# A change to a kernel

A Trainium2 kernel in raw Bass. Each change is traced through the code before it is run; then its result is given, and at the end why.

## The inputs

From the reference program:

~~~python
kernel_name = 'mk_dlrm_tower_d1_rec_r8_0ae9fb'
~~~

The reference program's inputs, by name, type and shape:

~~~text
dense_ctx: float32 [1024, 16]
ids: int32 [1024, 39]
tbl_0: float32 [12500, 16]
tbl_1: float32 [12500, 16]
tbl_2: float32 [1000, 16]
tbl_3: float32 [1000, 16]
tbl_4: float32 [12500, 16]
tbl_5: float32 [1250, 16]
tbl_6: float32 [125000, 16]
tbl_7: float32 [1250, 16]
tbl_8: float32 [1250, 16]
tbl_9: float32 [12500, 16]
tbl_10: float32 [1250, 16]
tbl_11: float32 [125000, 16]
tbl_12: float32 [125000, 16]
tbl_13: float32 [1000, 16]
tbl_14: float32 [12500, 16]
tbl_15: float32 [1250, 16]
tbl_16: float32 [1000, 16]
tbl_17: float32 [12500, 16]
tbl_18: float32 [1000, 16]
tbl_19: float32 [1250, 16]
tbl_20: float32 [12500, 16]
tbl_21: float32 [125000, 16]
tbl_22: float32 [1000, 16]
tbl_23: float32 [1000, 16]
tbl_24: float32 [125000, 16]
tbl_25: float32 [1250, 16]
tbl_26: float32 [125000, 16]
tbl_27: float32 [125000, 16]
tbl_28: float32 [1000, 16]
tbl_29: float32 [12500, 16]
tbl_30: float32 [12500, 16]
tbl_31: float32 [12500, 16]
tbl_32: float32 [1000, 16]
tbl_33: float32 [125000, 16]
tbl_34: float32 [12500, 16]
tbl_35: float32 [1000, 16]
tbl_36: float32 [12500, 16]
tbl_37: float32 [12500, 16]
tbl_38: float32 [12500, 16]
W_top1: float32 [400, 512]
b_top1: float32 [512]
W_top2: float32 [512, 256]
b_top2: float32 [256]
W_top3: float32 [256, 1]
L0_rec_W0: float32 [128, 1521]
L0_rec_b0: float32 [128]
L0_rec_W1: float32 [128, 4992]
L0_rec_b1: float32 [128]
L0_rec_W2: float32 [128, 4992]
L0_rec_b2: float32 [128]
~~~

## The kernel

This version passes the check below. Parts that the changes do not touch are left out, as marked.

~~~python
import concourse.bass as bass
from concourse import mybir
from contextlib import ExitStack
FIELDS, D, H = 39, 16, 128
P = 128
TABLES = FIELDS
def build_tower(nc, dense_ctx, ids, tables, W_top1, b_top1, W_top2, b_top2, W_top3, W0, b0, W1, b1, W2, b2, out):
    f32, f32r, i32 = mybir.dt.float32, mybir.dt.float32r, mybir.dt.int32
    ALU = mybir.AluOpType
    ACT = mybir.ActivationFunctionType
    AX = mybir.AxisListType
    BATCH = ids.shape[0]
    CHUNKS = BATCH // P
    COLS = D * P
    HALF = COLS // 2
    SHIFTS = FIELDS // 2 + 1
    WRAPPED = FIELDS + SHIFTS - 1
    TURNED = max(WRAPPED, P // 2 + 1)
    PER_TILE = P // FIELDS
    PAIR_TILES = -(-SHIFTS // PER_TILE)
    SHIFTS_OF = [min(PER_TILE, SHIFTS - PER_TILE * t) for t in range(PAIR_TILES)]
    ROWS_OF = [n * FIELDS for n in SHIFTS_OF]
    FIRST_SLOTS = 4
    BANK = 512
    GROUP = BANK // H
    GROUPS = -(-FIELDS // GROUP)
    TILES = 2 * PAIR_TILES
# ... lines 28 to 38 stand in the diff
                  for d in range(D)]
    DVE_BEFORE = [[sum(WIDTH[:g]) - ACT_BEFORE[d][g] for g in range(GROUPS + 1)] for d in range(D)]
    TERMS = [ACT_BEFORE[d][GROUPS] + 2 for d in range(D)]
# ... lines 42 to 49 left out
    def summed(c, d, fields):
        if d < 0:
            c, d = c - 1, d + D
# ... lines 53 to 59 stand in the diff
    Y_SLICE, Y_AT = 5, 7
    COPY_SLICE, CUR_FROM, MOVE_SLICE = 2, 4, 5
    X0T_SLICES = (6, 7)
    G_FIRST = 8
# ... lines 64 to 75 left out
    L0_AT = [(1, 2) if d == D - 1 else (3, 5) for d in range(D)]
    X1_HI_AT = {1: (6, 7), 0: (15, 4)}
    X1_LO_AT = {1: (7, 1), 0: (15, 6)}
# ... lines 79 to 91 stand in the diff
    with ctx:
        def sb(name, shape, dt=f32):
            return ctx.enter_context(nc.sbuf_tensor(name, shape, dt))
        def sem(name):
            return ctx.enter_context(nc.semaphore(name))
        w1_hi = sb("w1_hi", [P, FIELDS * H], f32r)
        w1_lo = sb("w1_lo", [P, FIELDS * H], f32r)
# ... lines 99 to 105 stand in the diff
        btop2 = sb("btop2", [P, M2 // P])
        b0_col = sb("b0_col", [P, 1])
        b2_col = sb("b2_col", [P, 1])
# ... lines 109 to 111 left out
        ident = sb("ident", [P, P])
        own = sb("own", [P, SAMPLES_PER_G])
        ids_sb = sb("ids_sb", [P, CHUNKS, FIELDS], i32)
        idx = sb("idx", [P, FIELDS], i32)
# ... lines 116 to 123 stand in the diff
        pairs_lo = sb("pairs_lo", [PER_TILE * FIELDS, 2, HALF], f32r)
        x1_hi = sb("x1_hi", [P, COLS], f32r)
        x1_lo = sb("x1_lo", [P, COLS], f32r)
# ... lines 127 to 141 stand in the diff
        w0_raw = x2_r[:, :, :].rearrange("p g h -> p (g h)")[:, 0:FIELDS * FIELDS]
        more_pairs = x2_r[:, :, :].rearrange("p (s g) h -> p s (g h)", s=2)[0:PER_TILE * FIELDS, :, :]
        v_raw = x2_s[:, :, :].rearrange("p d h -> p (d h)")[:, 0:SHIFTS * FIELDS]
        ring = ctx.enter_context(nc.psum_tensor("ring", [P, RING, BANK], f32))
        l0_ps = ctx.enter_context(nc.psum_tensor("l0_ps", [P, HALF], f32))
        side = ctx.enter_context(nc.psum_tensor("side", [P, 2, BANK], f32))
# ... lines 148 to 154 left out
                    loads(chunk, s) + SLOT_BEFORE[i] + 16 * SHIFTS_OF[TILE[i][1]])
        def loads(chunk, s):
# ... lines 157 to 163 stand in the diff
            sem("consts_made"), sem("zeroed"), sem("own_made"), sem("e_cleared"))
        bias_sums, v_made = sem("bias_sums"), sem("v_made")
# ... lines 166 to 172 stand in the diff
        x1_hi_ready, x1_lo_ready, z0_summed, z0_ready = (
            sem("x1_hi_ready"), sem("x1_lo_ready"), sem("z0_summed"), sem("z0_ready"))
        y_group, act_group, dve_unit = sem("y_group"), sem("act_group"), sem("dve_unit")
        x2_done = sem("x2_done")
# ... lines 177 to 183 stand in the diff
        block = ctx.enter_context(nc.Block())
        def twos(ap):
# ... lines 186 to 201 stand in the diff
            step(CHUNKS + 1, 1, layer1=False, following=False, previous=False, mlp=True, gathers=False)
        def halves(c, layer1, following):
            return [(1, c)] * layer1 + [(0, c + 1)] * following
# ... lines 205 to 208 left out
        def _(sp):
            sp.dma_start(ids_sb[:, :, :], ids.rearrange("(c p) f -> p c f", p=P)).then_inc(ids_in, 16)
            sp.dma_start(w0_raw, W0).then_inc(w0_in, 16)
            sp.dma_start(w12_raw, W1).then_inc(w1_in, 16)
            col = lambda a: a.rearrange("(p o) -> p o", o=1)
# ... lines 214 to 221 stand in the diff
                sp.dma_start(btop1[:, :], b_top1.rearrange("(t p) -> p t", p=P)).then_inc(top_in, 16)
                sp.dma_start(btop2[:, :], b_top2.rearrange("(t p) -> p t", p=P)).then_inc(top_in, 16)
            sp.wait_ge(setup_ps, SETUP - SETUP_W2)
            sp.dma_start(w12_raw, W2).then_inc(w2_in, 16)
            def step(c, odd, layer1, following, previous, mlp, gathers):
                def pair_tile(chunk, i):
# ... lines 228 to 234 left out
                    for n in range(SHIFTS_OF[t]):
                        s = PER_TILE * t + n
                        sp.dma_start(products[n * FIELDS:(n + 1) * FIELDS, :],
                                     x0_t[s:s + FIELDS, half * HALF:(half + 1) * HALF]).then_inc(loaded, 16)
                def rep(chunk, half):
                    after(sp, x0t_ready, 4 * chunk + 2 * half + 2)
                    after(sp, pair_made, PAIR_TILES * (2 * chunk + half))
                    for n in range(PER_TILE):
                        sp.dma_start(x0_rep[n * FIELDS:(n + 1) * FIELDS, :],
                                     x0_t[0:FIELDS, half * HALF:(half + 1) * HALF]).then_inc(rep_in, 16)
                def x2_write(chunk, q):
                    n = D // QUARTERS
# ... lines 247 to 272 stand in the diff
                    if layer1:
                        rep(c + 1, 0)
# ... lines 275 to 280 left out
                    rep(c + 1, 1)
                    pair_tile(c + 1, PAIR_TILES)
# ... lines 283 to 296 stand in the diff
                nc.gpsimd.indirect_dma_start(
                    e_in[:, f, :], None, tables[f], bass.IndirectOffsetOnAxis(ap=idx[:, f:f + 1], axis=0)
                ).then_inc(gathered, 16)
            pool.wait_ge(ids_in, 16)
            nc.gpsimd.tensor_copy(idx[:, :], ids_sb[:, 0, :]).then_inc(idx_ready, 1)
            nc.gpsimd.memset(ident[:, :], 0.0).then_inc(zeroed, 1)
# ... lines 303 to 309 stand in the diff
            def step(c, odd, layer1, following, previous, mlp, gathers):
                def next_index():
# ... lines 312 to 315 left out
                def multiply_pairs(chunk, i):
                    half, t = TILE[i]
                    n = TILES * chunk + i
                    rows = ROWS_OF[t]
# ... lines 320 to 324 left out
                    nc.gpsimd.tensor_tensor(products[0:rows, :], x0_rep[0:rows, :], products[0:rows, :],
                                            ALU.mult).then_inc(pair_made, 1)
                def lower_pairs(chunk, i):
                    n = TILES * chunk + i
                    rows = ROWS_OF[TILE[i][1]]
                    if isinstance(chunk, int) and chunk == 0 and i == PAIR_TILES + 1:
                        pool.wait_ge(pair_lo, n)
                    after(pool, pair_hi, n + 1)
                    after(pool, pair_used, n - 1)
# ... lines 334 to 357 stand in the diff
                    if gathers and d == INDEX_SLICE - 1:
                        next_index()
                    if gathers and d >= INDEX_SLICE:
# ... lines 361 to 366 left out
        def _(act):
            def setup_copy(batch, dst, rows, width):
                act.wait_ge(setup_ps, batch + 1)
                nc.scalar.activation(dst, ring[0:rows, batch % RING, 0:width], ACT.Copy).then_inc(setup_hi, 1)
            batch = 0
            for q in range(SETUP_V):
                act.wait_ge(setup_ps, batch + 1)
                for i, t in enumerate(range(4 * q, min(4 * q + 4, PAIR_TILES))):
                    rows = ROWS_OF[t]
                    last = nc.scalar.activation(v_hi[0:rows, t, :], ring[0:rows, batch % RING, i * H:(i + 1) * H],
                                                ACT.Copy)
                last.then_inc(setup_hi, 1)
# ... lines 379 to 384 left out
            def step(c, odd, layer1, following, previous, mlp, gathers):
# ... lines 386 to 390 left out
                def move_x0(d):
                    if following and d == MOVE_SLICE:
# ... lines 393 to 395 left out
                        if layer1:
                            act.wait_ge(dve_unit, summed(c, CUR_FROM, 0))
                        nc.scalar.activation(e_mid[:, 0:FIELDS, :], e_in[:, :, :], ACT.Copy)
                        nc.scalar.activation(e_mid[:, FIELDS:WRAPPED, :], e_in[:, 0:WRAPPED - FIELDS, :],
# ... lines 400 to 406 stand in the diff
                        chunk, i = made
                        n = TILES * chunk + i
                        rows = ROWS_OF[TILE[i][1]]
                        after(act, pair_made, n + 1)
                        after(act, pair_used, n - 1)
# ... lines 412 to 423 stand in the diff
                    if following and e in X0T_SLICES:
                        for q in range(2 * X0T_SLICES.index(e), 2 * X0T_SLICES.index(e) + 2):
                            after(act, x0t_ps, 4 * (c + 1) + q + 1)
                            for s in range(2):
# ... lines 428 to 447 stand in the diff
                                             bias=b2_sum[:, 0:1]).then_inc(z2_ready, 1)
                    if mlp and e == DENSE_SLICE:
                        after(act, dense_ps, c - 1)
                        nc.scalar.activation(dense_t, side[0:DENSE, 1, 0:P], ACT.Copy).then_inc(dense_ready, 1)
                    if mlp and e == H1_SLICE:
                        after(act, h1_ps, c - 1)
                        for m in range(M1 // P):
                            last = nc.scalar.activation(h1_sb[:, m, :], side[:, 1, m * P:(m + 1) * P], ACT.Relu,
                                                        bias=btop1[:, m:m + 1])
                        last.then_inc(h1_ready, 1)
                    if mlp and e == H2_SLICE:
                        after(act, h2_ps, c - 1)
                        for m in range(M2 // P):
                            last = nc.scalar.activation(h2_sb[:, m, :], side[:, 0, m * P:(m + 1) * P], ACT.Relu,
                                                        bias=btop2[:, m:m + 1])
                        last.then_inc(h2_ready, 1)
                    if mlp and e == Y_SLICE:
                        after(act, y_ps, c - 1)
                        nc.scalar.activation(y_sb[:, bass.ds(c - 2, 1)], side[:, 1, 0:1], ACT.Copy).then_inc(y_ready, 1)
                for d in range(D):
                    if not layer1:
                        move_x0(d)
                        side_work(d)
                        if following and d == X0T_SLICES[0] + 1:
                            act.wait_ge(x0t_ready, 2)
                            for n in range(PER_TILE):
                                act.dma_start(x0_rep[n * FIELDS:(n + 1) * FIELDS, :],
                                              x0_t[0:FIELDS, 0:HALF]).then_inc(rep_in, 16)
# ... lines 476 to 480 left out
                    n = D * c + d
                    if d == 0:
# ... lines 483 to 489 stand in the diff
                            side_work(d)
                        for half, chunk in halves(c, layer1, following):
# ... lines 492 to 500 left out
                        for i in range(WIDTH[g]):
                            j = GROUP * g + i
# ... lines 503 to 509 stand in the diff
            act.wait_ge(top_in, 96)
            steps(act, step)
        @block.vector
        def _(dve):
            dve.wait_ge(w0_in, 16)
            nc.vector.tensor_copy(v_raw[:, 0:FIELDS], w0_raw[:, 0:FIELDS * FIELDS:FIELDS + 1])
            for s in range(1, SHIFTS):
                for i0, i1, a, b in ((0, FIELDS - s, s, FIELDS * s),
# ... lines 518 to 522 left out
                    last = nc.vector.tensor_tensor(
# ... lines 524 to 526 left out
            last.then_inc(v_made, 1)
            dve.wait_ge(small_in, 48)
# ... lines 529 to 540 stand in the diff
                    dve.wait_ge(setup_hi, t // 4 + 1)
                last = nc.vector.tensor_tensor(v_lo[0:rows, t, :], ring[0:rows, t // 4, t % 4 * H:(t % 4 + 1) * H],
                                               v_hi[0:rows, t, :].bitcast(f32), ALU.subtract)
                if t % 4 == 3 or t == PAIR_TILES - 1:
                    last.then_inc(setup_lo, 1)
# ... lines 546 to 552 left out
            def step(c, odd, layer1, following, previous, mlp, gathers):
# ... lines 554 to 559 left out
                def z0_half(chunk, half, slot):
# ... lines 561 to 563 left out
                    nc.vector.tensor_reduce(dst, l0_ps[:, :].rearrange("p (d b) -> p b d", b=P),
                                            AX.X, ALU.add).then_inc(z0_summed, 1)
# ... lines 566 to 569 left out
                def first_pairs(d, g):
                    made = tile_made(c, d, layer1, following)
                    made_at, lo_at = (8, 9) if d == D - 1 else (MADE_MID, LO_MID)
                    if made and g in (made_at, lo_at):
# ... lines 574 to 576 left out
                        rows = ROWS_OF[t]
                        products, loaded, count = pair_slot(chunk, i)
                        if g == made_at:
                            after(dve, rep_in, 16 * PER_TILE * (2 * chunk + half + 1))
                            after(dve, loaded, count)
                            nc.vector.tensor_tensor(products[0:rows, :], x0_rep[0:rows, :], products[0:rows, :],
                                                    ALU.mult).then_inc(pair_made, 1)
# ... lines 584 to 589 left out
                def sum_terms(e, part):
                    d = e % D
                    if part == 0:
                        after(dve, act_group, scaled(c, e, GROUPS - 1))
                        after(dve, dve_unit, summed(c, e, DVE_BEFORE[d][GROUPS]))
# ... lines 595 to 601 stand in the diff
                        twos(x2_s[:, d % X2_SLOTS, h]),
                        terms[:, d % 2, a, 0:TERMS[d], :].rearrange("p a t b -> p a b t"), AX.X, ALU.add)
                    if part == SUM_PARTS - 1:
                        last.then_inc(x2_done, 1)
                def side_work(d, g):
                    for half, chunk in halves(c, layer1, following):
                        if (d, g) == X1_LO_AT[half]:
                            x1_lower(chunk, half)
                        if (d, g) == Z0_AT[half]:
                            z0_half(chunk, half, odd)
                    if not layer1:
# ... lines 613 to 619 stand in the diff
                        dve.wait_ge(e_cur_ready, c + 1)
# ... lines 621 to 623 left out
                    for g in range(GROUPS):
# ... lines 625 to 630 left out
                        for i in range(WIDTH[g]):
                            j = GROUP * g + i
# ... lines 633 to 647 stand in the diff
                        if d or previous:
# ... lines 649 to 655 left out
        def _(pe):
# ... lines 657 to 662 left out
            for q in range(SETUP_V):
                bank_free(batch)
                for i, t in enumerate(range(4 * q, min(4 * q + 4, PAIR_TILES))):
                    x = PER_TILE * FIELDS * t
                    rows = ROWS_OF[t]
                    last = nc.tensor.transpose(ring[0:rows, batch % RING, i * H:(i + 1) * H], v_raw[:, x:x + rows],
                                               ident[:, :])
                last.then_inc(setup_ps, 1)
                batch += 1
            for loaded in (w1_in, w2_in):
                pe.wait_ge(loaded, 16)
                for q in range(GROUPS):
                    bank_free(batch)
                    for i, j in enumerate(range(GROUP * q, min(GROUP * (q + 1), FIELDS))):
                        last = nc.tensor.transpose(ring[:, batch % RING, i * H:(i + 1) * H],
                                                   w12_raw[:, j * H:(j + 1) * H], ident[:, :])
                    last.then_inc(setup_ps, 1)
                    batch += 1
            def step(c, odd, layer1, following, previous, mlp, gathers):
                def layer0(chunk, i, x):
                    half, t = TILE[i]
                    rows = ROWS_OF[t]
# ... lines 685 to 692 left out
                    acc = l0_ps[:, x:x + BANK]
                    nc.tensor.matmul(acc, v_hi[0:rows, t, :], p_hi, start=(t == 0), stop=False)
                    nc.tensor.matmul(acc, v_lo[0:rows, t, :], p_hi, start=False, stop=False)
                    last = nc.tensor.matmul(acc, v_hi[0:rows, t, :], p_lo, start=False, stop=(t == PAIR_TILES - 1))
                    if x:
                        last.then_inc(pair_used, 1)
                def side_work(d, g):
# ... lines 700 to 724 stand in the diff
                        if m == 0:
                            after(pe, z2_ready, c - 1)
# ... lines 727 to 735 stand in the diff
                    if mlp and d == H2_SLICE and g in TWO_AT:
                        after(pe, h1_ready, c - 1)
                        m = TWO_AT.index(g)
                        for k in range(M1 // P):
                            last = nc.tensor.matmul(side[:, 0, m * P:(m + 1) * P],
                                                    wtop2[:, k, m * P:(m + 1) * P], h1_sb[:, k, :],
                                                    start=(k == 0), stop=(k == M1 // P - 1))
                        if m == M2 // P - 1:
                            last.then_inc(h2_ps, 1)
                    if mlp and d == Y_SLICE and g == Y_AT:
                        after(pe, h2_ready, c - 1)
                        for k in range(M2 // P):
                            last = nc.tensor.matmul(side[:, 1, 0:1], h2_sb[:, k, :], wtop3[:, k:k + 1],
                                                    start=(k == 0), stop=(k == M2 // P - 1))
                        last.then_inc(y_ps, 1)
                    if following and d in X0T_SLICES and g in TWO_AT:
                        q = 2 * X0T_SLICES.index(d) + TWO_AT.index(g)
# ... lines 753 to 760 stand in the diff
                            last = nc.tensor.transpose(side[0:TURNED, q % 2, i * P:(i + 1) * P],
# ... lines 762 to 783 stand in the diff
                for d in range(D):
                    if layer1 and d % (D // 2) == 0:
                        k = 2 * c + d // (D // 2) + 1
                        after(pe, x1_hi_ready, k)
                        after(pe, x1_lo_ready, k)
                    x = slice(d * P, (d + 1) * P)
                    for g in range(GROUPS):
# ... lines 791 to 801 stand in the diff
                            else:
                                after(pe, dve_unit, summed(c, e, DVE_BEFORE[e][b + 1]))
                            acc = ring[:, (GROUPS * d + g) % RING, 0:width]
# ... lines 805 to 809 left out
            pe.wait_ge(top_in, 96)
            pe.wait_ge(e_cleared, 1)
# ... lines 812 to 834 left out
~~~

## The check

Each version is built for the chip and then run in the instruction-level simulator with its race detector on. The run must end, and the outputs must be finite and agree with the reference within bounds. A version can fail by a data race, a semaphore race, a deadlock, NaN or inf, wrong values, a read of memory that it has not written, or a refusal by the build. The simulator fills memory that was never written with NaN and refuses most reads of bytes that still belong to an earlier tile.

## Change 1, to the kernel above

~~~diff
--- before.py
+++ after.py
@@ -28,11 +28,18 @@
     TILE = [(half, t) for half in range(2) for t in range(PAIR_TILES)]
     SLOT_BEFORE = [16 * sum(SHIFTS_OF[TILE[k][1]] for k in range(i % 2, i, 2)) for i in range(TILES + 2)]
     RING = 4
-    SAMPLES_PER_G = P // D
-    G_GROUPS = P // SAMPLES_PER_G
+    U_HALVES = 2
+    U_ROWS = P // U_HALVES
+    SAMPLES_PER_G = U_ROWS // D
+    G_GROUPS = U_ROWS // SAMPLES_PER_G
     GCOLS = FIELDS + 1
+    G_COLS = SAMPLES_PER_G * GCOLS
+    G_AT_ONCE = 2
+    G_ROUNDS = G_GROUPS // G_AT_ONCE
+    MATMULS_PER_ROUND = G_AT_ONCE * U_HALVES
     M1, M2 = W_top1.shape[1], W_top2.shape[1]
     DENSE = dense_ctx.shape[1]
+    DENSE_AT = 64
     ACT_GROUPS = [(0, 2, 4, 5, 7, 9) for d in range(D)]
     WIDTH = [min(GROUP, FIELDS - GROUP * g) for g in range(GROUPS)]
     ACT_BEFORE = [[sum(WIDTH[h] for h in range(g) if h in ACT_GROUPS[d]) for g in range(GROUPS + 1)]
@@ -53,7 +60,6 @@
         return sum(v[GROUPS] for v in DVE_BEFORE) * c + sum(v[GROUPS] for v in DVE_BEFORE[:d]) + fields
     TWO_AT = (6, 9)
     Z2_SLICES, Z2_FROM, Z2_AT_ONCE = (0, 1, 2), 4, 2
-    XB_SLICES, XB_AT = (0, 1), 6
     DENSE_SLICE = 2
     H1_SLICE, H1_AT = 3, (6, 7, 8, 9)
     H2_SLICE = 4
@@ -79,13 +85,12 @@
     Z0_AT = {1: (7, 7), 0: (15, 8)}
     MID, MOVE_MID, HI_MID = 3, 2, 5
     MADE_MID, LO_MID = 1, 7
-    BLOCK_FIRST, BLOCK_SLOTS = 7, 3
     GATHERS = (3, 3, 3, 3, 3, 0, 6, 5, 1, 1, 2, 2, 1, 2, 1, 3)
     INDEX_SLICE = 6
     LATE = sum(GATHERS[:INDEX_SLICE])
     assert sum(GATHERS) == FIELDS
     X2_WRITES = {13: 0, 2: 1, 6: 2}
-    X2_LAST_AFTER = 9
+    X2_LAST_AFTER, X0_AFTER = 9, 11
     X2_SLOTS = 8
     QUARTERS = 4
     ctx = ExitStack()
@@ -99,7 +104,7 @@
         w2_t = sb("w2_t", [P, FIELDS * H])
         v_hi = sb("v_hi", [PER_TILE * FIELDS, PAIR_TILES, H], f32r)
         v_lo = sb("v_lo", [PER_TILE * FIELDS, PAIR_TILES, H], f32r)
-        wtop1 = sb("wtop1", [P, 4, M1])
+        wtop1 = sb("wtop1", [P, 3, M1])
         wtop2 = sb("wtop2", [P, M1 // P, M2])
         wtop3 = sb("wtop3", [P, M2 // P])
         btop1 = sb("btop1", [P, M1 // P])
@@ -116,8 +121,13 @@
         e_in = sb("e_in", [P, FIELDS, D])
         e_both = sb("e_both", [P, WRAPPED + FIELDS, D])
         e_mid = e_both[:, 0:WRAPPED, :]
-        e_cur = e_both[:, WRAPPED:WRAPPED + FIELDS, :]
-        x0_t = sb("x0_t", [WRAPPED, COLS])
+        e_cur = e_both[:, WRAPPED:WRAPPED + FIELDS, :].rearrange("p f d -> p (f d)").rearrange(
+            "p (d f) -> p d f", f=FIELDS)
+        x0_wide = sb("x0_wide", [P, COLS])
+        x0_t = x0_wide[0:WRAPPED, :]
+        dense_rows = slice(DENSE_AT, DENSE_AT + DENSE)
+        wdense = x0_wide[dense_rows, 0:M1]
+        dense_t = x0_wide[dense_rows, M1:M1 + P]
         x0_rep = sb("x0_rep", [PER_TILE * FIELDS, HALF])
         pairs = sb("pairs", [PER_TILE * FIELDS, 2, HALF])
         pairs_hi = sb("pairs_hi", [PER_TILE * FIELDS, 2, HALF], f32r)
@@ -127,15 +137,13 @@
         terms = sb("terms", [P, 2, H // 2, max(TERMS), 2])
         x2_s = sb("x2_s", [P, X2_SLOTS, H])
         x2_r = sb("x2_r", [P, G_GROUPS, H])
-        xb = [sb(f"xb{i}", [P, G_GROUPS, FIELDS]) for i in range(2)]
-        blocks = sb("blocks", [P, BLOCK_SLOTS, SAMPLES_PER_G, GCOLS])
+        blocks = sb("blocks", [P, G_GROUPS, SAMPLES_PER_G, GCOLS])
         g_t = sb("g_t", [P, GCOLS, P])
         z0_part = sb("z0_part", [P, P])
         z0 = sb("z0", [P, 2, P])
         dense_raw = sb("dense_raw", [P, DENSE])
         y_sb = sb("y_sb", [P, CHUNKS])
         z2_sb = g_t[:, 0, :]
-        dense_t = g_t[0:DENSE, 1, :]
         h2_sb = g_t[:, 2:2 + M2 // P, :]
         h1_sb = g_t[:, 4:4 + M1 // P, :]
         w12_raw = g_t[:, :, :].rearrange("p j b -> p (j b)")[:, 0:FIELDS * H]
@@ -157,7 +165,8 @@
             elsewhere = sum(16 * SHIFTS_OF[i] for i in range(PAIR_TILES) if i % 2 == s and i % FIRST_SLOTS >= 2)
             return SLOT_BEFORE[TILES + s] * chunk - elsewhere
         y_dram = out.rearrange("(c p) o -> p (c o)", p=P)
-        x2_dram = nc.dram_tensor("x2_scratch", [D, P, H], f32, kind="Internal").ap()
+        x2_dram = nc.dram_tensor("x2_scratch", [U_HALVES, D, SAMPLES_PER_G, G_GROUPS, H], f32, kind="Internal").ap()
+        x0_dram = nc.dram_tensor("x0_scratch", [P, D, FIELDS], f32, kind="Internal").ap()
         w0_in, w1_in, w2_in, ids_in, dense_in, small_in, top_in = (
             sem(n) for n in ("w0_in", "w1_in", "w2_in", "ids_in", "dense_in", "small_in", "top_in"))
         consts_made, zeroed, own_made, e_cleared = (
@@ -166,7 +175,7 @@
         setup_ps, setup_hi, setup_lo = sem("setup_ps"), sem("setup_hi"), sem("setup_lo")
         idx_ready, gathered, e_mid_ready, e_cur_ready = (
             sem("idx_ready"), sem("gathered"), sem("e_mid_ready"), sem("e_cur_ready"))
-        x0t_ps, x0t_ready, xb_ps, xb_ready = sem("x0t_ps"), sem("x0t_ready"), sem("xb_ps"), sem("xb_ready")
+        x0t_ps, x0t_ready = sem("x0t_ps"), sem("x0t_ready")
         rep_in = sem("rep_in")
         pair_in = [sem(f"pair_in{s}") for s in range(FIRST_SLOTS)]
         pair_made, pair_hi, pair_lo, pair_used = sem("pair_made"), sem("pair_hi"), sem("pair_lo"), sem("pair_used")
@@ -177,7 +186,7 @@
         x2_out = [sem(f"x2_out{i}") for i in range(2)]
         x2_in = sem("x2_in")
         dense_ps, dense_ready = sem("dense_ps"), sem("dense_ready")
-        block_made, g_ps, g_ready = sem("block_made"), sem("g_ps"), sem("g_ready")
+        x0_out, blocks_in, g_ps, g_ready = sem("x0_out"), sem("blocks_in"), sem("g_ps"), sem("g_ready")
         z2_ps, z2_ready, h1_ps, h1_ready, h2_ps, h2_ready, y_ps, y_ready, y_out = (
             sem(n) for n in ("z2_ps", "z2_ready", "h1_ps", "h1_ready", "h2_ps", "h2_ready", "y_ps", "y_ready",
                              "y_out"))
@@ -186,16 +195,22 @@
             return ap.rearrange("p (a b) -> p a b", b=2)
         def term(d, t):
             return terms[:, d % 2, :, t, :]
+        def scale_of(j, d):
+            return e_mid[:, j, d:d + 1] if d < CUR_FROM else e_cur[:, d, j:j + 1]
         def after(eng, semaphore, count):
             if not isinstance(count, int) or count > 0:
                 eng.wait_ge(semaphore, count)
-        def steps(eng, step):
+        def steps(eng, step, unrolled=False):
             step(-1, 1, layer1=False, following=True, previous=False, mlp=False, gathers=True)
             step(0, 0, layer1=True, following=True, previous=False, mlp=False, gathers=True)
             step(1, 1, layer1=True, following=True, previous=True, mlp=False, gathers=True)
-            with eng.Fori(2, CHUNKS - 3, 2) as c:
-                step(c, 0, layer1=True, following=True, previous=True, mlp=True, gathers=True)
-                step(c + 1, 1, layer1=True, following=True, previous=True, mlp=True, gathers=True)
+            if unrolled:
+                for c in range(2, CHUNKS - 2):
+                    step(c, c % 2, layer1=True, following=True, previous=True, mlp=True, gathers=True)
+            else:
+                with eng.Fori(2, CHUNKS - 3, 2) as c:
+                    step(c, 0, layer1=True, following=True, previous=True, mlp=True, gathers=True)
+                    step(c + 1, 1, layer1=True, following=True, previous=True, mlp=True, gathers=True)
             step(CHUNKS - 2, 0, layer1=True, following=True, previous=True, mlp=True, gathers=False)
             step(CHUNKS - 1, 1, layer1=True, following=False, previous=True, mlp=True, gathers=False)
             step(CHUNKS, 0, layer1=False, following=False, previous=True, mlp=True, gathers=False)
@@ -214,8 +229,8 @@
             sp.dma_start(b0_col[:, :], col(b0)).then_inc(small_in, 16)
             sp.dma_start(b2_col[:, :], col(b2)).then_inc(small_in, 16)
             sp.dma_start(b1_rows[:, :], b1.rearrange("(o h) -> o h", o=1).to_broadcast([P, H])).then_inc(small_in, 16)
-            sp.dma_start(wtop1[:, 0:3, :], W_top1[0:3 * P, :].rearrange("(t p) m -> p t m", p=P)).then_inc(top_in, 16)
-            sp.dma_start(wtop1[0:DENSE, 3, :], W_top1[3 * P:, :]).then_inc(top_in, 16)
+            sp.dma_start(wtop1[:, :, :], W_top1[0:3 * P, :].rearrange("(t p) m -> p t m", p=P)).then_inc(top_in, 16)
+            sp.dma_start(wdense, W_top1[3 * P:, :]).then_inc(top_in, 16)
             sp.dma_start(wtop2[:, :, :], W_top2.rearrange("(t p) m -> p t m", p=P)).then_inc(top_in, 16)
             with nc.allow_non_contiguous_dma(reason="a few hundred words onto the partitions"):
                 sp.dma_start(wtop3[:, :], W_top3.rearrange("(t p) o -> p (t o)", p=P)).then_inc(top_in, 16)
@@ -247,26 +262,43 @@
                     after(sp, x2_done, D * chunk + n * (q + 1))
                     after(sp, x2_in, 16 * chunk)
                     x = n * q % X2_SLOTS
-                    sp.dma_start(x2_dram[n * q:n * (q + 1), :, :].rearrange("d b h -> b d h"),
-                                 x2_s[:, x:x + n, :]).then_inc(x2_out[q % 2], 16)
+                    for u in range(U_HALVES):
+                        sp.dma_start(x2_dram[u, n * q:n * (q + 1), :, :, :].rearrange("d v g h -> (v g) d h"),
+                                     x2_s[U_ROWS * u:U_ROWS * (u + 1), x:x + n, :]).then_inc(x2_out[q % 2], 16)
                 def x2_back():
                     x2_write(c - 1, QUARTERS - 1)
                     for i in range(2):
-                        after(sp, x2_out[i], 32 * c)
-                    after(sp, g_ps, G_GROUPS * (c - 1))
+                        after(sp, x2_out[i], 64 * c)
+                    after(sp, g_ps, U_HALVES * G_GROUPS * (c - 1))
                     sp.dma_start(x2_r[:, :, :],
-                                 x2_dram.rearrange("d (b g) h -> (d b) g h", g=G_GROUPS)
-                                 ).then_inc(x2_in, 16)
+                                 x2_dram.rearrange("u d v g h -> (u d v) g h")).then_inc(x2_in, 16)
+                def x0_write():
+                    after(sp, e_cur_ready, c + 1)
+                    after(sp, blocks_in, 16 * U_HALVES * SAMPLES_PER_G * c)
+                    sp.dma_start(x0_dram, e_cur).then_inc(x0_out, 16)
+                def blocks_back():
+                    after(sp, x0_out, 16 * c)
+                    after(sp, g_ps, U_HALVES * G_GROUPS * (c - 1))
+                    for u in range(U_HALVES):
+                        for v in range(SAMPLES_PER_G):
+                            b = U_ROWS * u + G_GROUPS * v
+                            sp.dma_start(
+                                blocks[U_ROWS * u + v:U_ROWS * (u + 1):SAMPLES_PER_G, :, v, 0:FIELDS],
+                                x0_dram[b:b + G_GROUPS, :, :].rearrange("g d f -> d g f")).then_inc(blocks_in, 16)
                 if mlp:
                     after(sp, dense_ps, c - 2)
                     sp.dma_start(dense_raw[:, :], dense_ctx[bass.ds((c - 2) * P, P), :]).then_inc(dense_in, 16)
                 if previous and not layer1:
+                    blocks_back()
                     x2_back()
                 if layer1:
                     for i in range(PAIR_TILES + 1, TILES):
                         pair_tile(c, i)
                         if previous and i == X2_LAST_AFTER:
                             x2_back()
+                            blocks_back()
+                        if i == X0_AFTER:
+                            x0_write()
                         if following and i in X2_WRITES:
                             x2_write(c, X2_WRITES[i])
                 if following:
@@ -283,14 +315,15 @@
                 if layer1 and not following:
                     for q in range(QUARTERS - 1):
                         x2_write(c, q)
-            steps(sp, step)
+            steps(sp, step, unrolled=True)
             for c0, c1 in ((0, CHUNKS - 1), (CHUNKS - 1, CHUNKS)):
                 sp.wait_ge(y_ready, c1)
                 with nc.allow_non_contiguous_dma(reason="a thousand words off the partitions"):
                     sp.dma_start(y_dram[:, c0:c1], y_sb[:, c0:c1]).then_inc(y_out, 16)
             sp.wait_ge(y_out, 32)
             for i in range(2):
-                sp.wait_ge(x2_out[i], 32 * CHUNKS)
+                sp.wait_ge(x2_out[i], 64 * CHUNKS)
+            sp.wait_ge(x0_out, 16 * CHUNKS)
         @block.gpsimd
         def _(pool):
             def gather(chunk, f):
@@ -303,7 +336,7 @@
             pool.wait_ge(zeroed, 1)
             nc.gpsimd.affine_select(out=ident[:, :], in_=ident[:, :], compare_op=ALU.not_equal, fill=1.0, base=0,
                                     pattern=[[-1, P]], channel_multiplier=1).then_inc(consts_made, 1)
-            nc.gpsimd.memset(e_cur, 0.0).then_inc(e_cleared, 1)
+            nc.gpsimd.memset(e_both[:, WRAPPED:WRAPPED + FIELDS, :], 0.0).then_inc(e_cleared, 1)
             pool.wait_ge(idx_ready, 1)
             for f in range(FIELDS):
                 gather(0, f)
@@ -334,24 +367,10 @@
                     nc.gpsimd.tensor_tensor(pairs_lo[0:rows, i % 2, :], pair_slot(chunk, i)[0][0:rows, :],
                                             pairs_hi[0:rows, i % 2, :].bitcast(f32),
                                             ALU.subtract).then_inc(pair_lo, 1)
-                def make_block(g):
-                    n = G_GROUPS * (c - 1) + g
-                    if g == 0:
-                        after(pool, xb_ready, 2 * c)
-                        pool.wait_ge(own_made, 3)
-                    after(pool, g_ps, n - min(g, BLOCK_SLOTS - 1))
-                    shape = [P, SAMPLES_PER_G, FIELDS]
-                    nc.gpsimd.tensor_tensor(
-                        blocks[:, g % BLOCK_SLOTS, :, 0:FIELDS],
-                        xb[1 - odd][:, g:g + 1, :].to_broadcast(shape),
-                        own[:, :].unsqueeze(2).to_broadcast(shape), ALU.mult).then_inc(block_made, 1)
                 for d in range(D):
                     made = tile_made(c, d, layer1, following) if layer1 else None
                     if made:
                         multiply_pairs(*made)
-                    if previous and BLOCK_FIRST <= d < BLOCK_FIRST + G_GROUPS // 2:
-                        for i in range(2):
-                            make_block(2 * (d - BLOCK_FIRST) + i)
                     if layer1 and following and d < INDEX_SLICE:
                         for f in range(FIELDS - LATE + sum(GATHERS[:d]), FIELDS - LATE + sum(GATHERS[:d + 1])):
                             gather(c + 1, f)
@@ -400,7 +419,9 @@
                                              ACT.Copy).then_inc(e_mid_ready, 1)
                     if layer1 and d == COPY_SLICE:
                         after(act, dve_unit, summed(c, 0, 0))
-                        nc.scalar.activation(e_cur[:, :, :], e_mid[:, 0:FIELDS, :], ACT.Copy).then_inc(e_cur_ready, 1)
+                        after(act, x0_out, 16 * c)
+                        nc.scalar.activation(e_cur, e_mid[:, 0:FIELDS, :].rearrange("p f d -> p d f"),
+                                             ACT.Copy).then_inc(e_cur_ready, 1)
                 def pair_upper(d):
                     made = tile_made(c, d, layer1, following)
                     if made:
@@ -412,12 +433,14 @@
                         nc.scalar.activation(pairs_hi[0:rows, i % 2, :], pair_slot(chunk, i)[0][0:rows, :],
                                              ACT.Copy).then_inc(pair_hi, 1)
                 def evacuate_g(chunk, r):
-                    for g in (r, r + 1):
-                        after(act, g_ps, G_GROUPS * chunk + g + 1)
-                        after(act, y_ps, chunk)
+                    after(act, g_ps, MATMULS_PER_ROUND * (G_ROUNDS * chunk + r + 1))
+                    after(act, y_ps, chunk)
+                    for u in range(U_HALVES):
+                        to = g_t[:, :, U_ROWS * u:U_ROWS * (u + 1)].rearrange("p j (v g) -> p j v g", g=G_GROUPS)
                         nc.scalar.activation(
-                            g_t[:, :, g::G_GROUPS],
-                            side[:, g % 2, 0:SAMPLES_PER_G * GCOLS].rearrange("p (b j) -> p j b", j=GCOLS),
+                            to[:, :, :, G_AT_ONCE * r:G_AT_ONCE * (r + 1)],
+                            side[:, u, 0:G_AT_ONCE * G_COLS].rearrange("p (g v j) -> p j v g", j=GCOLS,
+                                                                       v=SAMPLES_PER_G),
                             ACT.Copy).then_inc(g_ready, 1)
                 def side_work(d):
                     e = d - 1
@@ -428,20 +451,12 @@
                                 if layer1:
                                     after(act, pair_in[s], loads(c + 1, s))
                             after(act, rep_in, 16 * PER_TILE * 2 * (c + 1))
-                            after(act, xb_ps, 2 * (c + 1))
                             nc.scalar.activation(x0_t[:, q * BANK:(q + 1) * BANK], side[0:WRAPPED, q % 2, :],
                                                  ACT.Copy).then_inc(x0t_ready, 1)
-                    if layer1 and e in XB_SLICES:
-                        n = G_GROUPS // 2
-                        q = XB_SLICES.index(e)
-                        after(act, xb_ps, 2 * c + q + 1)
-                        after(act, block_made, G_GROUPS * (c - 1))
-                        nc.scalar.activation(xb[odd][:, n * q:n * (q + 1), :], side[:, 1, 0:n * FIELDS],
-                                             ACT.Copy).then_inc(xb_ready, 1)
                     if mlp and e < 0:
-                        evacuate_g(c - 2, G_GROUPS - 2)
+                        evacuate_g(c - 2, G_ROUNDS - 1)
                     if previous and G_FIRST <= e:
-                        evacuate_g(c - 1, 2 * (e - G_FIRST))
+                        evacuate_g(c - 1, e - G_FIRST)
                     if mlp and e == Z2_SLICES[-1]:
                         after(act, z2_ps, c - 1)
                         nc.scalar.activation(z2_sb, side[:, 0, 0:P], ACT.Identity,
@@ -483,7 +498,6 @@
                         act.wait_ge(e_mid_ready, c + 1)
                     if d == CUR_FROM:
                         act.wait_ge(e_cur_ready, c + 1)
-                    e_of = e_mid if d < CUR_FROM else e_cur
                     after(act, x2_done, n - 1)
                     for g in range(GROUPS):
                         if g == MID:
@@ -503,7 +517,7 @@
                             last = nc.scalar.activation(term(d, ACT_BEFORE[d][g] + i),
                                                         twos(ring[:, (GROUPS * d + g) % RING, i * H:(i + 1) * H]),
                                                         ACT.Copy,
-                                                        scale=e_of[:, j, d:d + 1])
+                                                        scale=scale_of(j, d))
                         last.then_inc(act_group, 1)
             act.wait_ge(small_in, 48)
             act.wait_ge(bias_sums, 2)
@@ -529,12 +543,13 @@
             nc.vector.tensor_scalar(b0_sum[:, :], b0_col[:, :], float(D), None, ALU.mult).then_inc(bias_sums, 1)
             nc.vector.tensor_scalar(b2_sum[:, :], b2_col[:, :], float(D), None, ALU.mult).then_inc(bias_sums, 1)
             dve.wait_ge(consts_made, 1)
-            nc.vector.tensor_reduce(own[:, :], ident[:, :].rearrange("p (d b) -> p b d", d=D), AX.X,
+            nc.vector.tensor_reduce(own[:, :], ident[:, :].rearrange("p (k v) -> p v k", v=SAMPLES_PER_G), AX.X,
                                     ALU.add).then_inc(own_made, 1)
-            dve.wait_ge(own_made, 1)
-            for i in range(BLOCK_SLOTS):
-                last = nc.vector.tensor_copy(blocks[:, i, :, FIELDS], own[:, :])
-            last.then_inc(own_made, 2)
+            nc.vector.memset(blocks[:, :, :, :].rearrange("p g v j -> p (g v j)"), 0.0).then_inc(own_made, 1)
+            dve.wait_ge(own_made, 2)
+            nc.vector.tensor_copy(
+                blocks[:, :, :, FIELDS],
+                own[:, :].unsqueeze(1).to_broadcast([P, G_GROUPS, SAMPLES_PER_G])).then_inc(own_made, 1)
             for t in range(PAIR_TILES):
                 rows = ROWS_OF[t]
                 if t % 4 == 0:
@@ -595,7 +610,7 @@
                         if d % (D // QUARTERS) == 0:
                             q = d // (D // QUARTERS)
                             chunk = c if e >= 0 else c - 1
-                            after(dve, x2_out[q % 2], 32 * chunk + 16 * (q // 2))
+                            after(dve, x2_out[q % 2], 64 * chunk + 32 * (q // 2))
                     h = slice(SUM_WIDTH * part, SUM_WIDTH * (part + 1))
                     a = slice(h.start // 2, h.stop // 2)
                     last = nc.vector.tensor_reduce(
@@ -613,7 +628,6 @@
                         first_pairs(d, g)
                 for d in range(D):
                     n = D * c + d
-                    e_of = e_mid if d < CUR_FROM else e_cur
                     if layer1 and d == 0:
                         dve.wait_ge(e_mid_ready, c + 1)
                     if layer1 and d == CUR_FROM:
@@ -633,15 +647,15 @@
                             y = twos(ring[:, (GROUPS * d + g) % RING, i * H:(i + 1) * H])
                             acc = term(d, TERMS[d] - 2 + unit % 2)
                             if unit == 0:
-                                nc.vector.scalar_tensor_tensor(out=acc, in0=y, scalar=e_of[:, j, d:d + 1],
+                                nc.vector.scalar_tensor_tensor(out=acc, in0=y, scalar=scale_of(j, d),
                                                                in1=twos(b1_rows[:, :]), op0=ALU.mult,
                                                                op1=ALU.add).then_inc(dve_unit, 1)
                             elif unit == 1:
-                                nc.vector.tensor_scalar(acc, y, e_of[:, j, d:d + 1], None,
+                                nc.vector.tensor_scalar(acc, y, scale_of(j, d), None,
                                                         ALU.mult).then_inc(dve_unit, 1)
                             else:
                                 after(dve, dve_unit, summed(c, d, unit - 1))
-                                nc.vector.scalar_tensor_tensor(out=acc, in0=y, scalar=e_of[:, j, d:d + 1],
+                                nc.vector.scalar_tensor_tensor(out=acc, in0=y, scalar=scale_of(j, d),
                                                                in1=acc, op0=ALU.mult,
                                                                op1=ALU.add).then_inc(dve_unit, 1)
                             unit += 1
@@ -700,25 +714,15 @@
                     if mlp and d in Z2_SLICES:
                         j0 = Z2_AT_ONCE * (GROUPS * Z2_SLICES.index(d) + g - Z2_FROM)
                         if j0 == 0:
-                            after(pe, g_ready, G_GROUPS * (c - 1))
+                            after(pe, g_ready, U_HALVES * G_ROUNDS * (c - 1))
                         for j in range(max(j0, 0), min(j0 + Z2_AT_ONCE, FIELDS)):
                             last = nc.tensor.matmul(side[:, 0, 0:P], w2_t[:, j * H:(j + 1) * H], g_t[:, j, :],
                                                     start=(j == 0), stop=(j == FIELDS - 1))
                             if j == FIELDS - 1:
                                 last.then_inc(z2_ps, 1)
-                    if layer1 and d in XB_SLICES and g == XB_AT:
-                        q = XB_SLICES.index(d)
-                        n = G_GROUPS // 2
-                        for i in range(n):
-                            r = q * n + i
-                            last = nc.tensor.transpose(side[:, 1, i * FIELDS:(i + 1) * FIELDS],
-                                                       x0_t[0:FIELDS, r::G_GROUPS],
-                                                       ident[0:FIELDS, 0:FIELDS])
-                        last.then_inc(xb_ps, 1)
                     if mlp and d == DENSE_SLICE and g == GROUPS - 1:
                         after(pe, dense_in, 16 * (c - 1))
-                        if layer1:
-                            after(pe, xb_ready, 2 * (c + 1))
+                        after(pe, g_ready, U_HALVES * G_ROUNDS * (c - 1))
                         nc.tensor.transpose(side[0:DENSE, 1, 0:P], dense_raw[:, :], ident[:, :]).then_inc(dense_ps, 1)
                     if mlp and d == H1_SLICE and g in H1_AT:
                         m = H1_AT.index(g)
@@ -727,9 +731,8 @@
                             after(pe, z0_ready, c - 1)
                             after(pe, dense_ready, c - 1)
                         for k, z in enumerate((z0[:, odd, :], g_t[:, FIELDS, :], z2_sb, dense_t)):
-                            rows = DENSE if k == 3 else P
-                            last = nc.tensor.matmul(side[:, 1, m * P:(m + 1) * P],
-                                                    wtop1[0:rows, k, m * P:(m + 1) * P], z,
+                            w = wdense if k == 3 else wtop1[:, k, :]
+                            last = nc.tensor.matmul(side[:, 1, m * P:(m + 1) * P], w[:, m * P:(m + 1) * P], z,
                                                     start=(k == 0), stop=(k == 3))
                         if m == M1 // P - 1:
                             last.then_inc(h1_ps, 1)
@@ -753,8 +756,7 @@
                         if q == 0:
                             after(pe, h2_ready, c - 1)
                             after(pe, y_ready, c - 1)
-                            after(pe, xb_ready, 2 * (c + 1))
-                            after(pe, g_ready, G_GROUPS * (c - 1))
+                            after(pe, g_ready, U_HALVES * G_ROUNDS * (c - 1))
                             after(pe, e_mid_ready, c + 2)
                         after(pe, x0t_ready, 4 * (c + 1) + q - 1)
                         for i in range(4):
@@ -762,22 +764,24 @@
                                                        e_both[:, 0:TURNED, 4 * q + i], ident[:, :])
                         last.then_inc(x0t_ps, 1)
                     if previous and G_FIRST <= d and g in TWO_AT:
-                        r = 2 * (d - G_FIRST) + TWO_AT.index(g)
-                        if r == 0:
+                        r = d - G_FIRST
+                        i = TWO_AT.index(g)
+                        if r == 0 and i == 0:
                             if following:
                                 after(pe, x0t_ready, 4 * (c + 2))
-                            elif layer1:
-                                after(pe, xb_ready, 2 * (c + 1))
                             after(pe, h2_ready, c - 1)
                             after(pe, y_ready, c - 1)
                             after(pe, x2_in, 16 * c)
-                        n = G_GROUPS * (c - 1) + r
-                        after(pe, block_made, n + 1)
-                        if r >= 2:
-                            after(pe, g_ready, n - 1)
-                        nc.tensor.matmul(side[:, r % 2, 0:SAMPLES_PER_G * GCOLS], x2_r[:, r, :],
-                                         blocks[:, r % BLOCK_SLOTS, :, :].rearrange("p b j -> p (b j)"),
-                                         start=True, stop=True).then_inc(g_ps, 1)
+                            after(pe, blocks_in, 16 * U_HALVES * SAMPLES_PER_G * c)
+                            pe.wait_ge(own_made, 3)
+                        if r and i == 0:
+                            after(pe, g_ready, U_HALVES * (G_ROUNDS * (c - 1) + r))
+                        n = G_AT_ONCE * r + i
+                        for u in range(U_HALVES):
+                            p = slice(U_ROWS * u, U_ROWS * (u + 1))
+                            nc.tensor.matmul(side[:, u, G_COLS * i:G_COLS * (i + 1)], x2_r[p, n, :],
+                                             blocks[p, n, :, :].rearrange("p v j -> p (v j)"),
+                                             start=True, stop=True).then_inc(g_ps, 1)
                     used = tile_multiplied(c, d, layer1, following)
                     if used and g in L0_AT[d]:
                         layer0(*used, L0_AT[d].index(g) * BANK)
@@ -791,11 +795,6 @@
                         if layer1:
                             width = WIDTH[g] * H
                             w = slice(g * BANK, g * BANK + width)
-                            if d in XB_SLICES and g == XB_AT:
-                                after(pe, x0t_ready, 4 * (c + 1))
-                                after(pe, xb_ready, 2 * c + XB_SLICES.index(d))
-                                if mlp:
-                                    after(pe, g_ready, G_GROUPS * (c - 1))
                             e, b = (d, g - RING) if g >= RING else (d - 1, g - RING + GROUPS)
                             if b in ACT_GROUPS[e]:
                                 after(pe, act_group, scaled(c, e, b))
~~~

### Trace

1. The hunks in order.
   - Constants: `U_HALVES`=2, `U_ROWS`=64, `SAMPLES_PER_G`=4, `G_GROUPS`=16, `G_COLS`=160, `G_ROUNDS`=8, `MATMULS_PER_ROUND`=4, `DENSE_AT`=64.
   - XB and BLOCK constants go; `X0_AFTER`=11 is new.
   - `wtop1` loses a slot. `e_cur` becomes a (d f) view. `x0_wide` holds `x0_t`, `wdense`, `dense_t`.
   - `xb` goes, `blocks` is [P,16,4,40], `dense_t` leaves `g_t`.
   - `x2_dram` is reshaped and `x0_dram` is new; semaphores `x0_out`, `blocks_in` replace `xb_*`, `block_made`.
   - `scale_of`; `steps(unrolled)` for SP.
   - SP: `x2_write` in two DMAs, `x0_write`, `blocks_back`, final waits.
   - Pool: memset of the `e_cur` bytes, `make_block` removed.
   - ACT: transposed copy into `e_cur`, new `evacuate_g`, xb work removed.
   - DVE: `own`, memset of `blocks`, ones column, `x2_out` counts.
   - PE: `g_ready` counts, xb transposes removed, `wdense`, G matmuls on 64 rows.

2. Space: `xb` frees 2*16*39*4 = 4992 B, `wtop1` 2048 B (M1=512 from four `H1_AT` entries), `own` 16 B. `blocks` grows from 3840 to 10240 B. The net is 656 B less per partition.

3. Does the index mapping agree? `x2_write` puts sample 64u+16v+g at `x2_dram[u,d,v,g]`; (v g) merges with strides 2048 and 128. `x2_back` reads "(u d v) g h", so `x2_r[64u+4d+v, g]` is that sample and slice d. `blocks_back` writes partitions 64u+v, step 4 (16 of them, one per d), column block v, from `x0_dram[b:b+16]` as "d g f" with b=64u+16v. For u=1, v=3: partitions 67..127, samples 112..127. This is the same sample for the same (partition, g). `own[p,v]` sums `ident[p,4k+v]`, which is 1 exactly where p%4==v. Zeros elsewhere come from the memset, and the DMA touches only the diagonal blocks. The product is right.

4. Evacuation: the matmul writes `side[:, u, 160i+40v+j]` with g=2r+i. The read is "(g v j) -> p j v g" over 320 columns, the write is `g_t[:, j, 64u+16v+g]` for g in 2r..2r+1. Shapes agree at [128,40,4,2], and the sample number is kept.

5. Do two `start=True` matmuls in one bank clear each other? Each i is a complete group of one matmul on disjoint columns. The Trainium skill's PSUM page says `first_mm` clears bits and not data, so i=1 leaves the i=0 columns. Row tiles 0 and 64 write different banks (u=0 and u=1), so the row-tile bank rule on that page is not met.

6. G counts. `g_ps`: 4 per round, 32 per chunk, matching `U_HALVES * G_GROUPS`. `g_ready`: 2 per round, 16 per chunk. Step 1 handles chunk 0: round 0 at d=8, round 1 waits `g_ready` >= 2, round 7 at d=15 waits 14. ACT at d=9..15 does rounds 0..6; round 7 follows in step 2 through `e < 0` with chunk c-2=0, waiting `g_ps` >= 32. PE at step 2 waits 16 before z2 and before the dense transpose, so neither bank is overwritten early. For c=CHUNKS+1 the wait is 16*CHUNKS, which is reachable.

7. Waits lost with xb. PE's `x0t_ready` 4*(c+1) at slices 0 and 1 guarded bank 1 and `x0_t`; those reads are gone. The first G still waits `x0t_ready` 4*(c+2) when following; when not following, `h2_ready` and `y_ready` cover the MLP's use of `side`. At X0T with c=0, `q == 0` waits 4+0-1=3, which covers its own bank's last reader. ACT's `xb_ps` wait protected `x0_t` from a PE reader that no longer exists; the DMA readers keep `loads` and `rep_in`.

8. `x0_t` against `wdense` and `dense_t`: WRAPPED=58, so `x0_t` covers partitions 0..57, the others 64 up, provided DENSE fits within 64. `TURNED`=65 concerns `side` and the slice of `e_both`, not `x0_wide`, and the copy takes `side[0:WRAPPED]`. Both dense matmul operands start at partition 64. `wdense` is loaded under `top_in`: six DMAs, 96, which PE waits. `dense_t` is rewritten only after `dense_ps` of a transpose issued after the previous chunk's H1, and matmuls complete in order by the Trainium skill's TensorE page.

9. `e_cur`: ACT's write in step c waits `x0_out` 16*c, so the previous chunk's DMA has read it. `x0_write` runs at i=11; PAIR_TILES=7 and TILES=14 give i=8..13, so it runs once in each layer-1 step, total 16*CHUNKS as the end expects. DVE and ACT read `e_cur[:, d, j:j+1]`, which matches the copied order. The transposes' extra rows 58..64 read `e_cur` bytes. These were zeroed under `e_cleared`; ACT's copy precedes its `e_mid_ready` increment, and the next copy comes after ACT's own `x0t_ps` waits.

10. `x0_dram`: `blocks_back` in step c waits `x0_out` 16*c; `x0_write` for chunk c follows and waits `blocks_in` 128*c. Step 0: zero. Step 1: eight DMAs, 128. No later DMA can fill the count early, because the next `blocks_back` waits `g_ps` 32*c, after PE's own `blocks_in` wait.

11. Can the first DMA into `blocks` race the DVE memset? For c=1 `g_ps` gives no wait. `x0_out` 16 needs `e_cur_ready` 1, which ACT gives at d=2 of step 0, after ring data that PE makes only after `x1_lo_ready`. DVE's `x1_lower` stands after `dve.wait_ge(own_made, 2)`, so the memset is complete. The ones column is byte-disjoint, and PE waits `own_made` 3. The suspicion closes.

12. `x2_out`: two DMAs per quarter, 64 per chunk per semaphore; DVE waits 64*chunk+32*(q//2), `x2_back` 64*c, the end 64*CHUNKS. For chunk 0, q=2 this is 32, both halves of q=0, and q=2's own writes need the sums after that wait.

13. Deadlock on SP? `x0_write` stalls SP until ACT's d=2, with tiles 12 and 13 not yet loaded. The slices in `tile_made` are left out. `X1_HI_AT[1]`=(6,7) places half 1's end at d=6, so tile 12 is used about d=5, after d=2; no cycle is shown. `steps` unrolled covers range(2, CHUNKS-2), the same chunks as the loop.

14. Forecast: no fault is found. The riskiest new access is the DMA into `blocks`, closed by `g_ps` 32*(c-1) behind it and `pe.wait` on `blocks_in` 128*c ahead of PE. The remaining doubt is the left-out tile schedule. The version is expected to pass.

Verdict before the run: it passes the check (chance of passing: 83 in 100).

### Result

The version passed the check. It also gave the right result on a Trainium2 chip.

## Why change 1 passed

A near version failed with a semaphore race:

~~~text
SemaphoreRace: DVE (I-7145) waits for semaphore $139 x2_out0 >= 16, which can be met by SP (I-132) (incremented it to 16) and also by SP (I-133) (incremented it to 32): on hardware the wait may pass after either.
~~~

From that version to this one:

~~~diff
--- before.py
+++ after.py
@@ -611,5 +611,5 @@
                             q = d // (D // QUARTERS)
                             chunk = c if e >= 0 else c - 1
-                            after(dve, x2_out[q % 2], 32 * chunk + 16 * (q // 2))
+                            after(dve, x2_out[q % 2], 64 * chunk + 32 * (q // 2))
                     h = slice(SUM_WIDTH * part, SUM_WIDTH * (part + 1))
                     a = slice(h.start // 2, h.stop // 2)
~~~

The easiest place to break is the reuse of `x2_s`. It has `X2_SLOTS = 8` slots and each quarter takes 4, so q=2 overwrites the slots of q=0. The kernel before the change sent a quarter by one DMA, so `32 * chunk + 16 * (q // 2)` named its completion. The change sends two DMAs, `for u in range(U_HALVES)`, each adding 16 to `x2_out[q % 2]`.

For chunk 0, q=2 the near version still waited for 16. The message says SP I-132 and SP I-133 can each meet that wait; likely they are the two halves of q=0. DVE could then overwrite rows that the other DMA has not yet read.

`64 * chunk + 32 * (q // 2)` waits for 32, the sum of both halves. No later increment can fill it: q=2's own writes wait for `x2_done` 12, which DVE reaches only after this wait. For chunk 1, q=0 the count is 64, all four DMAs of q=0 and q=2.

The deciding rule is in the message, and the Trainium skill's DMA page agrees: with two DMAs in flight on one semaphore, an intermediate value does not tell which bytes have landed. The near version on a chip is not run.

The trace in hindsight. The forecast was right. Step 12 decided it: it recounted two DMAs per quarter, 64 per chunk per semaphore, found 32 for chunk 0, q=2, and saw that q=2's own writes come after that wait. Step 14 ranked the DMA into `blocks` as riskiest; the near version broke at `x2_out` instead. Step 13 rested on the left-out `tile_made`: its tile 12 "about d=5" was a guess. The result settles that doubt, since the run ended without a deadlock in the simulator and gave the right result on the chip.

To carry over. When one DMA is split into several on the same semaphore, recount every wait on it so that each names the full sum of the DMAs it stands for, and check that each later DMA's increment is ordered after that wait or after the increments it counts.
